# A change to a kernel

A Trainium2 kernel in raw Bass. Each change is traced through the code before it is run; then its result is given, and at the end why.

## The inputs

The reference program's inputs, by name, type and shape:

~~~text
x: float32 [6250, 128]
src: int32 [206250]
dst: int32 [206250]
edge_attr_48: float32 [206250, 48]
L0_gnn_w_self: float32 [128, 128]
L0_gnn_w_neigh: float32 [128, 128]
L0_gnn_b_neigh: float32 [128]
L1_gnn_Wl: float32 [128, 128]
L1_gnn_bl: float32 [128]
L1_gnn_Wr: float32 [128, 128]
L1_gnn_gn_weight: float32 [128]
L1_gnn_gn_bias: float32 [128]
L1_gnn_mean_scale: float32 [128]
L2_gnn_W: float32 [3, 128, 128]
L2_gnn_att_src: float32 [3, 4, 32]
L2_gnn_att_dst: float32 [3, 4, 32]
L2_gnn_bias: float32 [3, 128]
L3_gnn_u: float32 [64, 16]
L3_gnn_W1: float32 [288, 256]
L3_gnn_b1: float32 [256]
L3_gnn_W2: float32 [256, 128]
L3_gnn_b2: float32 [128]
~~~

## The kernel

This version passes the check below. Parts that the changes do not touch are left out, as marked.

~~~python
from collections import namedtuple
from contextlib import ExitStack
import concourse.bass as bass
from concourse import mybir
P = 128
D = 128
HEADS = 4
HC = D // HEADS
HW = HC + 1
AW = HEADS * HW
ROW = AW + HEADS
LAYERS = 3
EA = 48
UD = 16
HID = 256
ROUND = 8
GROUP = 32
RG = GROUP // ROUND
TG = 7
SD_W = 2 * P + 4
EPS = 1e-5
SLOPE = 0.2
FAR = -1.0e30
EDGE_FAR = -3.0e38
F32 = mybir.dt.float32
I32 = mybir.dt.int32
BF16 = mybir.dt.bfloat16
ALU = mybir.AluOpType
ACT = mybir.ActivationFunctionType
AX = mybir.AxisListType
DVE_E = mybir.EngineType.DVE
PE_E = mybir.EngineType.PE
BOUNDED = "tile indices are clamped to the last tile when the table is made"
Geometry = namedtuple("Geometry", "nodes edges tiles chunks slots blocks rows groups")
def geometry(nodes, edges):
    tiles = -(-nodes // (P * TG)) * TG
    chunks = -(-edges // P)
    slots = -(-(chunks + tiles - 1) // (2 * GROUP)) * 2 * GROUP
    blocks = slots // P if slots % P == 0 else slots // P + 1
    return Geometry(nodes=nodes, edges=edges, tiles=tiles, chunks=chunks, slots=slots,
                    blocks=blocks, rows=blocks * P, groups=slots // GROUP)
def build_graph_network(nc, g, a, out):
    NT, NS, NB, NR, NG = g.tiles, g.slots, g.blocks, g.rows, g.groups
    NTG = NT // TG
    FREE_BANKS = 4
    FREE = 1
    table = nc.dram_tensor("row_table", [NT * P, ROW], F32).ap()
    slot_first = nc.dram_tensor("slot_first", [NR, 1], F32).ap()
    change_rows = nc.dram_tensor("change_rows", [NR, P + 1], F32).ap()
    slot_masks = nc.dram_tensor("slot_masks", [3, NR + GROUP], F32).ap()
    new_segment = nc.dram_tensor("new_segment", [NR * P], F32).ap()
    same_segment = nc.dram_tensor("same_segment", [NR * P], F32).ap()
    edge_stats = nc.dram_tensor("edge_stats", [NR * P, 2 * EA], F32).ap()
    with ExitStack() as ctx:
        def sb(name, shape, dt=F32):
            return ctx.enter_context(nc.sbuf_tensor(name, shape, dt))
        def sem(name):
            return ctx.enter_context(nc.semaphore(name))
        def sems(stage, names):
            return namedtuple(stage, names)(*[sem(f"{stage}_{n}") for n in names.split()])
        ctx.enter_context(nc.allow_non_contiguous_dma(reason="tables of indices, a few KB"))
        bank = ctx.enter_context(nc.psum_tensor("bank", [P, 8, 512], F32))
        X = sb("X", [P, NT, D])
        H = sb("H", [P, NT, ROW])
        acc = sb("acc", [P, NT * ROW])
        dst_local = sb("dst_local", [P, NR + 2 * GROUP])
        src_of = sb("src_of", [P, NR + 2 * GROUP])
        last_edge = sb("last_edge", [P, NR + 2 * GROUP], BF16)
        offsets = sb("offsets", [64, NR + 2 * GROUP], I32)
        dst_score = sb("dst_score", [P, NT * HEADS])
        gathered = sb("gathered", [P, 2 * GROUP, ROW])
        pick = sb("pick", [P, GROUP, P])
        staged_idx = sb("staged_idx", [P, 2 * GROUP], I32)
        node_stat = sb("node_stat", [P, 6, NT])
# ... lines 75 to 77 left out
        ident = sb("ident", [P, P])
        col_index = sb("col_index", [P, P])
        tri = sb("tri", [P, P])
        tri_strict = sb("tri_strict", [P, P])
        ones = sb("ones", [P, P])
        part_index = sb("part_index", [P, 1])
# ... lines 84 to 96 left out
        WEIGHTS = 2 * LAYERS * HEADS + 18 + LAYERS
        GW = TG * D
        scratch_mem = sb("scratch", [P, 6 * GW + 3 * TG * EA])
        def over(start, parts, *shape):
            size = 1
            for n in shape:
                size *= n
            v = scratch_mem[0:parts, start:start + size]
            return v.rearrange("p (a b) -> p a b", a=shape[0]) if len(shape) == 2 else v
# ... lines 106 to 119 left out
        raw, score, prob = (over(3584 + n * P, P, HEADS, GROUP) for n in range(3))
        masks = sb("masks", [HEADS, 2, 3, GROUP + 1])
        carry_f = sb("carry_f", [HEADS, GROUP + 1])
        carry_b = sb("carry_b", [HEADS, GROUP + 1])
        cross = sb("cross", [HEADS, 2, GROUP])
        pick_t = sb("pick_t", [P, 2, 4, P])
        log_scale = sb("log_scale", [1, HEADS])
        old_scale = sb("old_scale", [P, HEADS])
        acc_f = acc[:, :]
        sd_row = acc_f[:, 0:NB * SD_W].bitcast(I32).rearrange("p (k c) -> p k c", k=NB)
        dst_row = acc_f[:, NB * SD_W:NB * (SD_W + P + 1)].rearrange("p (k c) -> p k c", k=NB)
        big = gathered[:, :, :].rearrange("p a b -> p (a b)")
        def part(n):
            return big[:, n * NB * P:(n + 1) * NB * P]
# ... lines 134 to 140 left out
        pick_f = pick[:, :, :].rearrange("p a b -> p (a b)")
        flag_a = pick_f[:, 0:NB * P].rearrange("p (k c) -> p k c", k=NB)
        flag_b = pick_f[:, NB * P:2 * NB * P].rearrange("p (k c) -> p k c", k=NB)
        change_keep = pick_f[:, 0:NB * (P + 1)].rearrange("p (k c) -> p k c", k=NB)
        masks_row = big[0:1, 0:3 * (NR + GROUP)].rearrange("p (m n) -> p m n", m=3)
        line_a, line_b, line_c, line_d = (acc[0:1, n * NR:(n + 1) * NR] for n in range(4))
        edge_cmp = part(1).bitcast(I32).rearrange("p (k c) -> p k c", k=NB)
        tile_cols = over(0, P, NB, 33)
# ... lines 149 to 158 left out
        iota_i = sb("iota_i", [P, P], I32)
        iota_s = sb("iota_s", [P, 1 + NB], I32)
        acc_t = acc[:, :].rearrange("p (t w) -> p t w", w=ROW)
        score_t = dst_score[:, :].rearrange("p (t h) -> p t h", h=HEADS)
        rows_a = bank[:, 0:4, :].rearrange("p a b -> p (a b)")
        rows_b = bank[:, 4:8, :].rearrange("p a b -> p (a b)")
        pre = sems("pre", "x_loaded weights_loaded tables_loaded zeroed iota const counted prefixed placed spread "
                          "firsts_stored indexed rows_gathered firsts_gathered split turned_a copied_a turned_b "
                          "copied_b edge_flags flags_stored changes changes_stored w_turned w_copied w_made w_kept "
                          "ends_turned masks_ready masks_stored tail_zeroed")
        dve_tick = sem("vector_tick")
# ... lines 170 to 176 left out
                        "stats_gathered hid_bias")
        mean = sems("mean", "staged gathered0 gathered1 gathered2 gathered3 picked loaded0 loaded1 turned "
                            "scanned turned_back copied stored0 stored1 summed added")
        att = sems("att", "staged picked turned copied dst_scored summed added flags0 flags1 "
                          "scored score_rows firsts ends crossed cross_rows maxima max_back shifted prob "
                          "log_scale scale_rows scale weighted used")
        att_gathered = [[sem(f"att{n}_gathered{b}") for b in range(2)] for n in range(LAYERS)]
# ... lines 184 to 187 left out
        RNG = GROUP // ROUND
        ROUNDS = NS // ROUND
        PAIRS = NG // 2
        MEAN_W = D + 1
        QG = GROUP // 4
        block = ctx.enter_context(nc.Block())
        @block.sync
        def _(sp):
# ... lines 196 to 236 left out
            sp.wait_ge(pre.changes, 1)
            sp.dma_start(change_rows.rearrange("(k q) e -> q k e", q=P), change_keep
                         ).then_inc(pre.changes_stored, 16)
            sp.wait_ge(pre.masks_ready, 1)
            sp.dma_start(slot_masks.unsqueeze(0), masks_row).then_inc(pre.masks_stored, 16)
            with sp.Fori(0, NTG) as i:
                sp.wait_ge(n0.rows, i + 1)
# ... lines 244 to 272 left out
                             H[:, bass.ds(i * TG, TG), :]).then_inc(n2.stored, 16)
            sp.wait_ge(pre.changes_stored, 16)
            sp.wait_ge(pre.masks_stored, 16)
            sp.sem_inc(att.used, FREE)
            for n in range(LAYERS):
                with sp.Fori(0, PAIRS) as it:
                    for b in range(2):
                        sp.wait_ge(att.used, n * NG + it * 2 + b + FREE)
                        slot = it * (2 * GROUP) + b * GROUP
# ... lines 282 to 285 left out
                        sp.dma_start(masks[:, b, :, :],
                                     slot_masks[:, bass.ds(slot, GROUP + 1)].unsqueeze(0)
                                     .to_broadcast([HEADS, 3, GROUP + 1])).then_inc(att_flags[b], 16)
                if n < LAYERS - 1:
                    with sp.Fori(0, NTG) as i:
                        sp.wait_ge(n3.rows, n * NTG + i + 1)
                        sp.dma_start(table.rearrange("(t p) w -> p t w", p=P)[:, bass.ds(i * TG, TG), :],
# ... lines 293 to 315 left out
            def mean_gathers(n):
                with pool.Fori(0, NG) as it:
                    for q in range(RNG):
                        pool.wait_ge(mean.staged, n * (ROUNDS + RNG - 1) + it * RNG + q + 1)
                        pool.sem_inc(tick, 1)
                        for k in range(q * ROUND, (q + 1) * ROUND):
                            pool.indirect_dma_start(gathered[:, k, :], None, table,
                                                    bass.IndirectOffsetOnAxis(staged_idx[:, k:k + 1], 0)
                                                    ).then_inc(mean_gathered[q], 16)
# ... lines 325 to 356 left out
        def _(act):
            def turned_copy(src, dst, wait, count, done):
                act.wait_ge(wait, count)
                nc.scalar.copy(dst, src).then_inc(done, 1)
            def square_root(s, base):
                with act.Fori(0, NTG) as i:
                    act.wait_ge(s.var, base + i + 1)
                    nc.scalar.activation(small[:, 2, :], small[:, 1, :], ACT.Sqrt).then_inc(s.root, 1)
# ... lines 365 to 368 left out
            def stage(n, r, q):
                nc.scalar.copy(staged_idx[:, q * ROUND:(q + 1) * ROUND],
                               src_of[:, bass.ds(r * ROUND, ROUND)] if not isinstance(r, int) else
                               src_of[:, r * ROUND:(r + 1) * ROUND]).then_inc(mean.staged, 1)
# ... lines 373 to 393 left out
            def stores_landed(eng, n):
                for b in range(2):
                    eng.wait_ge(mean_stored[b], 16 * ((n + 1) * (ROUNDS // 2) + FREE))
# ... lines 397 to 415 left out
            def att_copies(s, k):
                with act.Fori(0, NTG) as i:
                    act.wait_ge(s.var, k + i + 1)
            with act.Fori(0, NTG) as i:
                act.wait_ge(n2.var, i + 1)
                nc.scalar.activation(small[:, 2, :], small[:, 1, :], ACT.Sqrt).then_inc(n2.root, 1)
                act.wait_ge(n2.turned2, i + 1)
                nc.scalar.copy(tr_a[:, :, :], bank[:, 0:TG, 0:P]).then_inc(n2.copied2, 1)
            for n in range(LAYERS):
                for b in range(2):
                    nc.scalar.copy(staged_idx[:, b * GROUP:(b + 1) * GROUP],
                                   src_of[:, b * GROUP:(b + 1) * GROUP]).then_inc(att.staged, 1)
                def copy_picks(base):
                    for j in range(GROUP // 4):
                        act.wait_ge(att.turned, base + j + 1)
                        act.wait_ge(att.dst_scored, base + j + 1)
                        nc.scalar.copy(pick_t[:, j % 2, :, :].rearrange("p k e -> p (k e)"),
                                       bank[:, j % 2, :]).then_inc(att.copied, 1)
                if n == 0:
                    act.sem_inc(att.dst_scored, 2)
                copy_picks(n * (NG + 1) * QG)
                with act.Fori(0, PAIRS) as it:
                    for b in range(2):
                        act.wait_ge(att_gathered[n][b], 16 * GROUP + it * (16 * GROUP))
# ... lines 440 to 444 left out
                        act.wait_ge(att.scale_rows, n * NG + it * 2 + b + 1)
                        nc.scalar.activation(old_scale[:, :], bank[:, 5, 128:128 + HEADS], ACT.Exp
                                             ).then_inc(att.scale, 1)
                        copy_picks(n * (NG + 1) * QG + (b + 1) * QG + it * (2 * QG))
                with act.Fori(0, NTG) as i:
                    act.wait_ge(n3.scored, n * 2 * NTG + i * 2 + 1)
                    nc.scalar.activation(selfs[:, 3:5, :, :], selfs[:, 3:5, :, :], ACT.Exp).then_inc(n3.weights, 1)
# ... lines 452 to 469 left out
        def _(pe):
# ... lines 471 to 540 left out
            def banks_left(n):
                pe.wait_ge(mean.copied, (n + 1) * ROUNDS + FREE)
                pe.wait_ge(mean.added, FREE_BANKS + (n + 1) * NS)
# ... lines 544 to 567 left out
            def table_rows(ready, turned, copied, product, i, base, n):
                pe.wait_ge(ready, base + i + 1)
                for t in range(TG):
                    mm = pe.transpose(bank[:, t, 0:P], xn[:, t, :], ident[:, :])
                mm.then_inc(turned, 1)
                pe.wait_ge(copied, base + i + 1)
                for t in range(TG):
                    mm = pe.matmul(bank[:, t, P:2 * P + 2 * HEADS], tr_a[:, t, :], w_att[:, n, :],
                                   start=True, stop=True)
                mm.then_inc(product, 1)
            with pe.Fori(0, NTG) as i:
                table_rows(n2.next, n2.turned2, n2.copied2, n2.product2, i, 0, 0)
            for n in range(LAYERS):
                def turn_picks(j, base, base_round):
                    if j % 2 == 0:
                        pe.wait_ge(att.picked, base_round + j // 2 + 1)
                    pe.wait_ge(att.copied, base + j + 1)
                    for k in range(4):
                        mm = pe.transpose(bank[:, j % 2, k * P:(k + 1) * P], pick[:, 4 * j + k, :], ident[:, :])
                    mm.then_inc(att.turned, 1)
                def score_quarter(j, slot, base):
                    _, at = nc.values_load_multi_w_load_instructions(
                        offsets[32:33, bass.ds(slot + 4 * j, 4)], engines=[PE_E], min_val=0,
                        max_val=(NT - 1) * HEADS, skip_runtime_bounds_check_because=BOUNDED)
                    pe.wait_ge(att.copied, base + j + 3)
                    for k in range(4):
                        c = (4 * j + k) * HEADS
                        mm = pe.matmul(bank[:, 2, c:c + HEADS], pick_t[:, j % 2, k, :],
                                       dst_score[:, bass.ds(at[k], HEADS)], start=True, stop=True)
                    mm.then_inc(att.dst_scored, 1)
                if n == 0:
                    pe.sem_inc(att.copied, 2)
                    pe.sem_inc(att.added, FREE_BANKS)
                for j in range(QG + 1):
                    if j < QG:
                        turn_picks(j, n * (NG + 1) * QG, n * (NG + 1) * RNG)
                    if j:
                        score_quarter(j - 1, 0, n * (NG + 1) * QG)
                with pe.Fori(0, PAIRS) as it:
                    for b in range(2):
                        done = n * NG + it * 2 + b
# ... lines 609 to 626 left out
                            mm = pe.transpose(bank[:, 4, h * GROUP:(h + 1) * GROUP],
                                              seg_m[:, h * P:(h + 1) * P], ident[0:GROUP, 0:GROUP])
                        mm.then_inc(att.max_back, 1)
                        pe.wait_ge(att.log_scale, done + 1)
                        pe.matmul(bank[:, 5, 128:128 + HEADS], pick[0:1, 0, :], log_scale[:, :],
                                  start=True, stop=True).then_inc(att.scale_rows, 1)
                        next_slot = it * (2 * GROUP) + (b + 1) * GROUP
                        next_base = n * (NG + 1) * QG + it * (2 * QG) + (b + 1) * QG
                        next_round = n * (NG + 1) * RNG + it * (2 * RNG) + (b + 1) * RNG
                        for q in range(RNG + 1):
                            if q < RNG:
                                pe.wait_ge(att.weighted, n * NG * RNG + it * (2 * RNG) + b * RNG + q + 1)
                            for k in range(q * ROUND, min(q + 1, RNG) * ROUND):
                                pe.wait_ge(att.added, n * NS + it * (2 * GROUP) + b * GROUP + k + 1)
                                pe.matmul(bank[:, 4 + k % 4, 0:ROW], pick[:, k, :], gathered[:, b * GROUP + k, :],
                                          start=True, stop=True).then_inc(att.summed, 1)
                            if q:
                                for j in (2 * q - 2, 2 * q - 1):
                                    turn_picks(j, next_base, next_round)
                                    if j:
                                        score_quarter(j - 1, next_slot, next_base)
                        score_quarter(QG - 1, next_slot, next_base)
                if n < LAYERS - 1:
                    with pe.Fori(0, NTG) as i:
                        table_rows(n3.next, n3.turned, n3.copied, n3.product, i, n * NTG, n + 1)
# ... lines 652 to 677 left out
        def _(dve):
            def then(*_):
                dve.drain()
# ... lines 681 to 766 left out
            dve.tensor_tensor(dst_row[:, :, 0:P], dst_row[:, :, 0:P], tmp.unsqueeze(2).to_broadcast([P, NB, P]),
                              ALU.subtract)
            dve.memset(tile_cols[:, :, :], 0.0)
            then()
            dve.tensor_copy(tile_cols[:, :, 0], tile_of)
            dve.tensor_copy(tile_cols[:, :, 32], tile_of).then_inc(pre.split, 1)
            dve.memset(dst_local[:, NR:], -1.0)
            dve.memset(src_of[:, NR:], 0.0)
            dve.memset(last_edge[:, NR:], 0.0)
            dve.memset(offsets[:, :], 0).then_inc(pre.tail_zeroed, 1)
            then()
            dve.wait_ge(pre.turned_b, 2 * NB)
            dve.tensor_copy(last_edge[:, 0:NR], rows_a[:, 0:NR]).then_inc(pre.copied_b, 1)
            dve.tensor_scalar(offsets[0:1, 0:NR], rows_b[0:1, 0:NR], float(ROW), None, ALU.mult)
            dve.tensor_scalar(offsets[32:33, 0:NR], rows_b[32:33, 0:NR], float(HEADS), None, ALU.mult
                              ).then_inc(pre.copied_b, 1)
            dve.wait_ge(pre.ends_turned, 2 * NB)
            dve.memset(masks_row, FAR)
# ... lines 785 to 804 left out
            dve.tensor_tensor(b1[:, :], b1[:, :], bank[:, 7, 0:2], ALU.add).then_inc(pre.w_kept, 1)
            dve.wait_ge(pre.x_loaded, 16)
            dve.wait_ge(pre.changes_stored, 16)
            then()
            dve.memset(H[:, :, D:ROW], 1.0)
            with dve.Fori(0, NTG) as i:
                layer_norm(X[:, bass.ds(i * TG, TG), :], H[:, bass.ds(i * TG, TG), 0:D], n0, i + 1
# ... lines 812 to 816 left out
            def build_picks(where, slot):
                return dve.tensor_tensor(pick[:, where:where + ROUND, :],
                                         dst_local[:, bass.ds(slot, ROUND)].unsqueeze(2).to_broadcast([P, ROUND, P]),
                                         col_index[:, :].unsqueeze(1).to_broadcast([P, ROUND, P]), ALU.is_equal)
            def add_sums(s, slot, base, k0, width):
                for k in range(k0, k0 + ROUND):
                    if k % 4 == 0:
                        _, at = nc.values_load_multi_w_load_instructions(
                            offsets[0:1, bass.ds(slot + k, 4)], engines=[DVE_E], min_val=0, max_val=(NT - 1) * ROW,
                            skip_runtime_bounds_check_because=BOUNDED)
                    row = acc[:, bass.ds(at[k % 4], width)]
                    dve.wait_ge(s.summed, base + k + 1)
                    dve.tensor_tensor(row, row, bank[:, 4 + k % 4, 0:width], ALU.add).then_inc(s.added, 1)
                    then()
            def mean_vector(n):
                if n == 0:
                    dve.sem_inc(mean.turned_back, FREE)
                with dve.Fori(0, NG) as it:
                    for q in range(RNG):
                        r = n * ROUNDS + q
                        build_picks(q * ROUND, it * GROUP + q * ROUND).then_inc(mean.picked, 1)
                        dve.wait_ge(mean.turned, it * RNG + r + 1)
                        dve.wait_ge(mean.turned_back, it * RNG + r + FREE)
                        for c in range(2):
                            scan = dve.tensor_tensor_scan(
                                ea_scan[:, c * 512:(c + 1) * 512], ea_flag[:, q % 2, c * 512:(c + 1) * 512],
                                bank[0:EA, c, :], ea_scan[:, 1023 - 512 * c:1024 - 512 * c],
                                ALU.add if n == 0 else ALU.mult, ALU.max if n == 0 else ALU.add)
                            if c == 0:
                                then()
                        scan.then_inc(mean.scanned, 1)
                        add_sums(mean, it * GROUP, n * NS + it * GROUP + FREE, q * ROUND, MEAN_W)
            def stores_landed(n):
                for b in range(2):
                    dve.wait_ge(mean_stored[b], 16 * ((n + 1) * (ROUNDS // 2) + FREE))
                dve.wait_ge(mean.turned_back, (n + 1) * ROUNDS + FREE)
# ... lines 853 to 876 left out
            def mean_of(i):
                dve.tensor_tensor(sq[:, :, :], acc_t[:, bass.ds(i * TG, TG), 0:D],
                                  inv_degree[:, bass.ds(i * TG, TG)].unsqueeze(2).to_broadcast([P, TG, D]), ALU.mult)
                return dve.tensor_copy(xn[:, :, :], H[:, bass.ds(i * TG, TG), 0:D])
# ... lines 881 to 929 left out
            def write_rows(i, n):
                rows = H[:, bass.ds(i * TG, TG), :]
                head_rows = rows[:, :, 0:AW].rearrange("p t (h c) -> p t h c", h=HEADS)
                dve.sem_inc(dve_tick, 1)
                dve.tensor_copy(head_rows[:, :, :, 0:HC],
                                bank[:, 0:TG, P:2 * P].rearrange("p t (h c) -> p t h c", h=HEADS))
                dve.tensor_copy(head_rows[:, :, :, HC], ones[:, 0:TG * HEADS].rearrange("p (t h) -> p t h", t=TG))
                dve.tensor_copy(score_t[:, bass.ds(i * TG, TG), :], bank[:, 0:TG, 2 * P + HEADS:2 * P + 2 * HEADS])
                return dve.tensor_copy(rows[:, :, AW:ROW], bank[:, 0:TG, 2 * P:2 * P + HEADS])
            with dve.Fori(0, NTG) as i:
                x_group = X[:, bass.ds(i * TG, TG), :]
# ... lines 941 to 960 left out
            for n in range(LAYERS):
                if n:
                    dve.memset(acc[:, :], 0.0)
                dve.memset(carry_f[:, :], FAR)
                dve.memset(carry_b[:, :], FAR)
                for q in range(RNG):
                    build_picks(q * ROUND, q * ROUND).then_inc(att.picked, 1)
                with dve.Fori(0, PAIRS) as it:
                    for b in range(2):
                        done = n * NG + it * 2 + b
                        slot = it * (2 * GROUP) + b * GROUP
                        rows = gathered[:, b * GROUP:(b + 1) * GROUP, :]
                        dve.wait_ge(att_gathered[n][b], 16 * GROUP + it * (16 * GROUP))
                        dve.wait_ge(att.dst_scored, 2 + n * (NG + 1) * QG + it * (2 * QG) + (b + 1) * QG)
                        dve.tensor_tensor(raw[:, :, :], rows[:, :, AW:ROW].rearrange("p s h -> p h s"), edp, ALU.add)
                        then()
                        dve.scalar_tensor_tensor(out=score[:, :, :], in0=raw[:, :, :], scalar=SLOPE,
# ... lines 978 to 991 left out
                        dve.tensor_tensor(cross[:, 0, :], carry_f[:, 0:GROUP], masks[:, b, 0, 0:GROUP], ALU.add)
                        dve.tensor_tensor(cross[:, 1, :], carry_b[:, 1:GROUP + 1], masks[:, b, 0, 1:GROUP + 1],
                                          ALU.add).then_inc(att.crossed, 1)
                        then()
                        dve.tensor_copy(carry_f[:, 0:1], carry_f[:, GROUP:GROUP + 1])
                        dve.wait_ge(att.cross_rows, done + 1)
                        dve.tensor_copy(cross_rows[:, :], bank[0:GROUP, 5, 64:72])
# ... lines 999 to 1006 left out
                        then()
                        dve.tensor_tensor_scan(seg_m[:, ::-1], end_flag[:, b, ::-1], seg_f[:, ::-1], FAR,
                                               ALU.add, ALU.max).then_inc(att.maxima, 1)
                        dve.wait_ge(att.max_back, done + 1)
                        dve.tensor_tensor(score[:, :, :], score[:, :, :], back, ALU.subtract
                                          ).then_inc(att.shifted, 1)
                        dve.tensor_tensor(log_scale[:, :], cross_rows[0:1, 0:HEADS], bank[0:1, 4, 0:P:GROUP],
# ... lines 1014 to 1018 left out
                            offsets[0:1, bass.ds(slot, 1)], engines=[DVE_E], min_val=0, max_val=(NT - 1) * ROW,
                            skip_runtime_bounds_check_because=BOUNDED)
                        dve.wait_ge(att.scale, done + 1)
                        first = acc[:, bass.ds(at[0], AW)].rearrange("p (h c) -> p h c", h=HEADS)
                        dve.tensor_tensor(first, first, old_scale[:, :].unsqueeze(2).to_broadcast([P, HEADS, HW]),
                                          ALU.mult).then_inc(att.used, 1)
                        dve.wait_ge(att.prob, done + 1)
                        for q in range(RNG + 1):
                            if q < RNG:
                                part_rows = rows[:, q * ROUND:(q + 1) * ROUND, 0:AW].rearrange(
                                    "p s (h c) -> p s h c", h=HEADS)
                                dve.tensor_tensor(part_rows, part_rows,
                                                  prob[:, :, q * ROUND:(q + 1) * ROUND].rearrange("p h s -> p s h")
                                                  .unsqueeze(3).to_broadcast([P, ROUND, HEADS, HW]), ALU.mult
                                                  ).then_inc(att.weighted, 1)
                            if q:
                                add_sums(att, slot, 2 * GROUP + n * NS + slot, (q - 1) * ROUND, ROW)
                                build_picks((q - 1) * ROUND, slot + GROUP + (q - 1) * ROUND).then_inc(att.picked, 1)
                with dve.Fori(0, NTG) as i:
                    k = n * 2 * NTG + i * 2
                    own = H[:, bass.ds(i * TG, TG), :]
# ... lines 1040 to 1054 left out
                    def heads(v):
                        return v[:, :, 0:AW].rearrange("p t (h c) -> p t h c", h=HEADS)
# ... lines 1057 to 1100 left out
_ARGS = ["x", "chunks", "dst_line", "edge_attr", "w_self", "w_neigh", "b_neigh", "w_l", "w_r", "b_l", "gn_weight",
         "gn_bias", "mean_scale", "w_att", "att_src", "att_dst", "att_bias", "u", "w1", "b1", "w2", "b2"]
def kernel(x, src, dst, edge_attr_48, L0_gnn_w_self, L0_gnn_w_neigh, L0_gnn_b_neigh, L1_gnn_Wl, L1_gnn_bl,
# ... lines 1104 to 1109 left out
    def padded(v, length, value):
        v = np.asarray(v)
        return np.concatenate([v, np.full((length - v.shape[0],) + v.shape[1:], value, v.dtype)])
# ... lines 1113 to 1130 left out
    for name in _ARGS:
        v = np.ascontiguousarray(arrays[name])
        feeds[f"in_{name}"] = v
        aps[name] = nc.dram_tensor(f"in_{name}", v.shape, mybir.dt.from_np(v.dtype), kind="ExternalInput").ap()
    out = nc.dram_tensor("out_x", (g.tiles * P, D), F32, kind="ExternalOutput").ap()
# ... lines 1136 to 1139 left out
~~~

## The check

Each version is built for the chip and then run in the instruction-level simulator with its race detector on. The run must end, and the outputs must be finite and agree with the reference within bounds. A version can fail by a data race, a semaphore race, a deadlock, NaN or inf, wrong values, a read of memory that it has not written, or a refusal by the build. The simulator fills memory that was never written with NaN and refuses most reads of bytes that still belong to an earlier tile.

## Change 1, to the kernel above

~~~diff
--- before.py
+++ after.py
@@ -20,6 +20,8 @@
 SD_W = 2 * P + 4
 EPS = 1e-5
 SLOPE = 0.2
+PARTS = 3
+LEAD = 4
 FAR = -1.0e30
 EDGE_FAR = -3.0e38
 F32 = mybir.dt.float32
@@ -47,6 +49,7 @@
     table = nc.dram_tensor("row_table", [NT * P, ROW], F32).ap()
     slot_first = nc.dram_tensor("slot_first", [NR, 1], F32).ap()
     change_rows = nc.dram_tensor("change_rows", [NR, P + 1], F32).ap()
+    dst_rows = nc.dram_tensor("dst_rows", [NR + GROUP, P], BF16).ap()
     slot_masks = nc.dram_tensor("slot_masks", [3, NR + GROUP], F32).ap()
     new_segment = nc.dram_tensor("new_segment", [NR * P], F32).ap()
     same_segment = nc.dram_tensor("same_segment", [NR * P], F32).ap()
@@ -68,6 +71,7 @@
         last_edge = sb("last_edge", [P, NR + 2 * GROUP], BF16)
         offsets = sb("offsets", [64, NR + 2 * GROUP], I32)
         dst_score = sb("dst_score", [P, NT * HEADS])
+        dst_parts = sb("dst_parts", [P, NT * PARTS * HEADS], BF16)
         gathered = sb("gathered", [P, 2 * GROUP, ROW])
         pick = sb("pick", [P, GROUP, P])
         staged_idx = sb("staged_idx", [P, 2 * GROUP], I32)
@@ -122,7 +126,8 @@
         carry_f = sb("carry_f", [HEADS, GROUP + 1])
         carry_b = sb("carry_b", [HEADS, GROUP + 1])
         cross = sb("cross", [HEADS, 2, GROUP])
-        pick_t = sb("pick_t", [P, 2, 4, P])
+        pick_t = scratch_mem[:, 3968:3968 + GROUP * P // 2].bitcast(BF16).rearrange("p (k e) -> p k e", k=GROUP)
+        pick_dist = sb("pick_dist", [P, ROUND, P], BF16)
         log_scale = sb("log_scale", [1, HEADS])
         old_scale = sb("old_scale", [P, HEADS])
         acc_f = acc[:, :]
@@ -142,6 +147,9 @@
         flag_a = pick_f[:, 0:NB * P].rearrange("p (k c) -> p k c", k=NB)
         flag_b = pick_f[:, NB * P:2 * NB * P].rearrange("p (k c) -> p k c", k=NB)
         change_keep = pick_f[:, 0:NB * (P + 1)].rearrange("p (k c) -> p k c", k=NB)
+        half = NB * (P + 1) + P
+        dst_bf = pick_f[:, half:half + NB * P // 2].bitcast(BF16).rearrange("p (k c) -> p k c", k=NB)
+        dst_tail = pick_f[0:GROUP, half + NB * P // 2:half + (NB + 1) * P // 2].bitcast(BF16)
         masks_row = big[0:1, 0:3 * (NR + GROUP)].rearrange("p (m n) -> p m n", m=3)
         line_a, line_b, line_c, line_d = (acc[0:1, n * NR:(n + 1) * NR] for n in range(4))
         edge_cmp = part(1).bitcast(I32).rearrange("p (k c) -> p k c", k=NB)
@@ -159,11 +167,12 @@
         iota_i = sb("iota_i", [P, P], I32)
         iota_s = sb("iota_s", [P, 1 + NB], I32)
         acc_t = acc[:, :].rearrange("p (t w) -> p t w", w=ROW)
+        parts_t = dst_parts[:, :].rearrange("p (t m h) -> p t m h", m=PARTS, h=HEADS)
         score_t = dst_score[:, :].rearrange("p (t h) -> p t h", h=HEADS)
         rows_a = bank[:, 0:4, :].rearrange("p a b -> p (a b)")
         rows_b = bank[:, 4:8, :].rearrange("p a b -> p (a b)")
         pre = sems("pre", "x_loaded weights_loaded tables_loaded zeroed iota const counted prefixed placed spread "
-                          "firsts_stored indexed rows_gathered firsts_gathered split turned_a copied_a turned_b "
+                          "firsts_stored dst_kept dst_stored indexed rows_gathered firsts_gathered split turned_a copied_a turned_b "
                           "copied_b edge_flags flags_stored changes changes_stored w_turned w_copied w_made w_kept "
                           "ends_turned masks_ready masks_stored tail_zeroed")
         dve_tick = sem("vector_tick")
@@ -177,7 +186,7 @@
                         "stats_gathered hid_bias")
         mean = sems("mean", "staged gathered0 gathered1 gathered2 gathered3 picked loaded0 loaded1 turned "
                             "scanned turned_back copied stored0 stored1 summed added")
-        att = sems("att", "staged picked turned copied dst_scored summed added flags0 flags1 "
+        att = sems("att", "staged picked rows_loaded turned dst_scored summed added flags0 flags1 "
                           "scored score_rows firsts ends crossed cross_rows maxima max_back shifted prob "
                           "log_scale scale_rows scale weighted used")
         att_gathered = [[sem(f"att{n}_gathered{b}") for b in range(2)] for n in range(LAYERS)]
@@ -237,6 +246,9 @@
             sp.wait_ge(pre.changes, 1)
             sp.dma_start(change_rows.rearrange("(k q) e -> q k e", q=P), change_keep
                          ).then_inc(pre.changes_stored, 16)
+            sp.wait_ge(pre.dst_kept, 1)
+            sp.dma_start(dst_rows[0:NR, :].rearrange("(k q) e -> q k e", q=P), dst_bf).then_inc(pre.dst_stored, 16)
+            sp.dma_start(dst_rows[NR:NR + GROUP, :], dst_tail).then_inc(pre.dst_stored, 16)
             sp.wait_ge(pre.masks_ready, 1)
             sp.dma_start(slot_masks.unsqueeze(0), masks_row).then_inc(pre.masks_stored, 16)
             with sp.Fori(0, NTG) as i:
@@ -273,8 +285,13 @@
                              H[:, bass.ds(i * TG, TG), :]).then_inc(n2.stored, 16)
             sp.wait_ge(pre.changes_stored, 16)
             sp.wait_ge(pre.masks_stored, 16)
+            sp.wait_ge(pre.dst_stored, 32)
+            def load_dst(slot):
+                sp.dma_start(pick_t, dst_rows[bass.ds(slot, GROUP), :].unsqueeze(0).to_broadcast([P, GROUP, P])
+                             ).then_inc(att.rows_loaded, 16)
             sp.sem_inc(att.used, FREE)
             for n in range(LAYERS):
+                load_dst(0)
                 with sp.Fori(0, PAIRS) as it:
                     for b in range(2):
                         sp.wait_ge(att.used, n * NG + it * 2 + b + FREE)
@@ -286,6 +303,8 @@
                         sp.dma_start(masks[:, b, :, :],
                                      slot_masks[:, bass.ds(slot, GROUP + 1)].unsqueeze(0)
                                      .to_broadcast([HEADS, 3, GROUP + 1])).then_inc(att_flags[b], 16)
+                        sp.wait_ge(att.dst_scored, n * (NG + 1) + it * 2 + b + 1)
+                        load_dst(slot + GROUP)
                 if n < LAYERS - 1:
                     with sp.Fori(0, NTG) as i:
                         sp.wait_ge(n3.rows, n * NTG + i + 1)
@@ -421,19 +440,20 @@
                 nc.scalar.activation(small[:, 2, :], small[:, 1, :], ACT.Sqrt).then_inc(n2.root, 1)
                 act.wait_ge(n2.turned2, i + 1)
                 nc.scalar.copy(tr_a[:, :, :], bank[:, 0:TG, 0:P]).then_inc(n2.copied2, 1)
+            def act_picks(where, slot):
+                act.drain()
+                for k in range(ROUND):
+                    nc.scalar.activation(pick_dist[:, k, :], col_index[:, :], ACT.Abs, scale=-1.0,
+                                         bias=dst_local[:, bass.ds(slot + k, 1)])
+                act.drain()
+                nc.scalar.activation(pick[:, where:where + ROUND, :], pick_dist[:, :, :], ACT.Relu, scale=-1.0,
+                                     bias=ones[:, 0:1]).then_inc(att.picked, 1)
             for n in range(LAYERS):
                 for b in range(2):
                     nc.scalar.copy(staged_idx[:, b * GROUP:(b + 1) * GROUP],
                                    src_of[:, b * GROUP:(b + 1) * GROUP]).then_inc(att.staged, 1)
-                def copy_picks(base):
-                    for j in range(GROUP // 4):
-                        act.wait_ge(att.turned, base + j + 1)
-                        act.wait_ge(att.dst_scored, base + j + 1)
-                        nc.scalar.copy(pick_t[:, j % 2, :, :].rearrange("p k e -> p (k e)"),
-                                       bank[:, j % 2, :]).then_inc(att.copied, 1)
-                if n == 0:
-                    act.sem_inc(att.dst_scored, 2)
-                copy_picks(n * (NG + 1) * QG)
+                for q in range(RNG):
+                    act_picks(q * ROUND, q * ROUND)
                 with act.Fori(0, PAIRS) as it:
                     for b in range(2):
                         act.wait_ge(att_gathered[n][b], 16 * GROUP + it * (16 * GROUP))
@@ -445,7 +465,10 @@
                         act.wait_ge(att.scale_rows, n * NG + it * 2 + b + 1)
                         nc.scalar.activation(old_scale[:, :], bank[:, 5, 128:128 + HEADS], ACT.Exp
                                              ).then_inc(att.scale, 1)
-                        copy_picks(n * (NG + 1) * QG + (b + 1) * QG + it * (2 * QG))
+                        slot = it * (2 * GROUP) + (b + 1) * GROUP
+                        for q in range(RNG):
+                            act.wait_ge(att.summed, 2 * GROUP + n * NS + slot - GROUP + (q + 1) * ROUND)
+                            act_picks(q * ROUND, slot + q * ROUND)
                 with act.Fori(0, NTG) as i:
                     act.wait_ge(n3.scored, n * 2 * NTG + i * 2 + 1)
                     nc.scalar.activation(selfs[:, 3:5, :, :], selfs[:, 3:5, :, :], ACT.Exp).then_inc(n3.weights, 1)
@@ -578,31 +601,22 @@
             with pe.Fori(0, NTG) as i:
                 table_rows(n2.next, n2.turned2, n2.copied2, n2.product2, i, 0, 0)
             for n in range(LAYERS):
-                def turn_picks(j, base, base_round):
-                    if j % 2 == 0:
-                        pe.wait_ge(att.picked, base_round + j // 2 + 1)
-                    pe.wait_ge(att.copied, base + j + 1)
-                    for k in range(4):
-                        mm = pe.transpose(bank[:, j % 2, k * P:(k + 1) * P], pick[:, 4 * j + k, :], ident[:, :])
-                    mm.then_inc(att.turned, 1)
-                def score_quarter(j, slot, base):
+                def score_quarter(j, slot):
                     _, at = nc.values_load_multi_w_load_instructions(
                         offsets[32:33, bass.ds(slot + 4 * j, 4)], engines=[PE_E], min_val=0,
-                        max_val=(NT - 1) * HEADS, skip_runtime_bounds_check_because=BOUNDED)
-                    pe.wait_ge(att.copied, base + j + 3)
-                    for k in range(4):
-                        c = (4 * j + k) * HEADS
-                        mm = pe.matmul(bank[:, 2, c:c + HEADS], pick_t[:, j % 2, k, :],
-                                       dst_score[:, bass.ds(at[k], HEADS)], start=True, stop=True)
-                    mm.then_inc(att.dst_scored, 1)
+                        max_val=(NT - 1) * PARTS * HEADS, skip_runtime_bounds_check_because=BOUNDED)
+                    for k in range(4 * j, 4 * j + 4):
+                        for part_no in range(PARTS):
+                            mm = pe.matmul(bank[:, 2, k * HEADS:(k + 1) * HEADS], pick_t[:, k, :],
+                                           dst_parts[:, bass.ds(at[k % 4] + part_no * HEADS, HEADS)],
+                                           start=part_no == 0, stop=part_no == PARTS - 1)
+                    if j == QG - 1:
+                        mm.then_inc(att.dst_scored, 1)
                 if n == 0:
-                    pe.sem_inc(att.copied, 2)
                     pe.sem_inc(att.added, FREE_BANKS)
-                for j in range(QG + 1):
-                    if j < QG:
-                        turn_picks(j, n * (NG + 1) * QG, n * (NG + 1) * RNG)
-                    if j:
-                        score_quarter(j - 1, 0, n * (NG + 1) * QG)
+                pe.wait_ge(att.turned, n * 2 * (NG + 1) + 2)
+                for j in range(QG):
+                    score_quarter(j, 0)
                 with pe.Fori(0, PAIRS) as it:
                     for b in range(2):
                         done = n * NG + it * 2 + b
@@ -630,22 +644,17 @@
                         pe.wait_ge(att.log_scale, done + 1)
                         pe.matmul(bank[:, 5, 128:128 + HEADS], pick[0:1, 0, :], log_scale[:, :],
                                   start=True, stop=True).then_inc(att.scale_rows, 1)
-                        next_slot = it * (2 * GROUP) + (b + 1) * GROUP
-                        next_base = n * (NG + 1) * QG + it * (2 * QG) + (b + 1) * QG
-                        next_round = n * (NG + 1) * RNG + it * (2 * RNG) + (b + 1) * RNG
-                        for q in range(RNG + 1):
-                            if q < RNG:
-                                pe.wait_ge(att.weighted, n * NG * RNG + it * (2 * RNG) + b * RNG + q + 1)
-                            for k in range(q * ROUND, min(q + 1, RNG) * ROUND):
-                                pe.wait_ge(att.added, n * NS + it * (2 * GROUP) + b * GROUP + k + 1)
-                                pe.matmul(bank[:, 4 + k % 4, 0:ROW], pick[:, k, :], gathered[:, b * GROUP + k, :],
-                                          start=True, stop=True).then_inc(att.summed, 1)
-                            if q:
-                                for j in (2 * q - 2, 2 * q - 1):
-                                    turn_picks(j, next_base, next_round)
-                                    if j:
-                                        score_quarter(j - 1, next_slot, next_base)
-                        score_quarter(QG - 1, next_slot, next_base)
+                        pe.wait_ge(att.picked, n * (NG + 1) * RNG + it * (2 * RNG) + (b + 1) * RNG)
+                        for k in range(GROUP):
+                            first = n * NS + it * (2 * GROUP) + b * GROUP
+                            pe.wait_ge(att.weighted, first + k + 1)
+                            pe.wait_ge(att.added, first + k + 1)
+                            pe.matmul(bank[:, 4 + k % 4, 0:ROW], pick[:, k, :], gathered[:, b * GROUP + k, :],
+                                      start=True, stop=True).then_inc(att.summed, 1)
+                            if k == 3:
+                                pe.wait_ge(att.turned, n * 2 * (NG + 1) + it * 4 + 2 * (b + 2))
+                            if k % 4 == 3:
+                                score_quarter(k // 4, it * (2 * GROUP) + (b + 1) * GROUP)
                 if n < LAYERS - 1:
                     with pe.Fori(0, NTG) as i:
                         table_rows(n3.next, n3.turned, n3.copied, n3.product, i, n * NTG, n + 1)
@@ -767,9 +776,11 @@
             dve.tensor_tensor(dst_row[:, :, 0:P], dst_row[:, :, 0:P], tmp.unsqueeze(2).to_broadcast([P, NB, P]),
                               ALU.subtract)
             dve.memset(tile_cols[:, :, :], 0.0)
+            dve.memset(dst_tail, -1.0)
             then()
             dve.tensor_copy(tile_cols[:, :, 0], tile_of)
             dve.tensor_copy(tile_cols[:, :, 32], tile_of).then_inc(pre.split, 1)
+            dve.tensor_copy(dst_bf, dst_row[:, :, 0:P]).then_inc(pre.dst_kept, 1)
             dve.memset(dst_local[:, NR:], -1.0)
             dve.memset(src_of[:, NR:], 0.0)
             dve.memset(last_edge[:, NR:], 0.0)
@@ -778,7 +789,7 @@
             dve.wait_ge(pre.turned_b, 2 * NB)
             dve.tensor_copy(last_edge[:, 0:NR], rows_a[:, 0:NR]).then_inc(pre.copied_b, 1)
             dve.tensor_scalar(offsets[0:1, 0:NR], rows_b[0:1, 0:NR], float(ROW), None, ALU.mult)
-            dve.tensor_scalar(offsets[32:33, 0:NR], rows_b[32:33, 0:NR], float(HEADS), None, ALU.mult
+            dve.tensor_scalar(offsets[32:33, 0:NR], rows_b[32:33, 0:NR], float(PARTS * HEADS), None, ALU.mult
                               ).then_inc(pre.copied_b, 1)
             dve.wait_ge(pre.ends_turned, 2 * NB)
             dve.memset(masks_row, FAR)
@@ -805,6 +816,7 @@
             dve.tensor_tensor(b1[:, :], b1[:, :], bank[:, 7, 0:2], ALU.add).then_inc(pre.w_kept, 1)
             dve.wait_ge(pre.x_loaded, 16)
             dve.wait_ge(pre.changes_stored, 16)
+            dve.wait_ge(pre.dst_stored, 32)
             then()
             dve.memset(H[:, :, D:ROW], 1.0)
             with dve.Fori(0, NTG) as i:
@@ -828,6 +840,17 @@
                     dve.wait_ge(s.summed, base + k + 1)
                     dve.tensor_tensor(row, row, bank[:, 4 + k % 4, 0:width], ALU.add).then_inc(s.added, 1)
                     then()
+            def add_sum(slot, summed, added, k):
+                if k % 4 == 0:
+                    _, at = nc.values_load_multi_w_load_instructions(
+                        offsets[0:1, bass.ds(slot + k, 4)], engines=[DVE_E], min_val=0, max_val=(NT - 1) * ROW,
+                        skip_runtime_bounds_check_because=BOUNDED)
+                    tile_at[:] = at
+                row = acc[:, bass.ds(tile_at[k % 4], ROW)]
+                dve.wait_ge(att.added, added + k)
+                dve.wait_ge(att.summed, summed + k + 1)
+                dve.tensor_tensor(row, row, bank[:, 4 + k % 4, 0:ROW], ALU.add).then_inc(att.added, 1)
+            tile_at = [None] * 4
             def mean_vector(n):
                 if n == 0:
                     dve.sem_inc(mean.turned_back, FREE)
@@ -934,7 +957,16 @@
                 dve.tensor_copy(head_rows[:, :, :, 0:HC],
                                 bank[:, 0:TG, P:2 * P].rearrange("p t (h c) -> p t h c", h=HEADS))
                 dve.tensor_copy(head_rows[:, :, :, HC], ones[:, 0:TG * HEADS].rearrange("p (t h) -> p t h", t=TG))
-                dve.tensor_copy(score_t[:, bass.ds(i * TG, TG), :], bank[:, 0:TG, 2 * P + HEADS:2 * P + 2 * HEADS])
+                dst_scores = bank[:, 0:TG, 2 * P + HEADS:2 * P + 2 * HEADS]
+                rest = selfs[:, 0, :, :]
+                dve.tensor_copy(score_t[:, bass.ds(i * TG, TG), :], dst_scores)
+                dve.tensor_copy(parts_t[:, bass.ds(i * TG, TG), 0, :], dst_scores)
+                for part_no in range(1, PARTS):
+                    then()
+                    dve.tensor_tensor(rest, rest if part_no > 1 else dst_scores,
+                                      parts_t[:, bass.ds(i * TG, TG), part_no - 1, :], ALU.subtract)
+                    then()
+                    dve.tensor_copy(parts_t[:, bass.ds(i * TG, TG), part_no, :], rest)
                 return dve.tensor_copy(rows[:, :, AW:ROW], bank[:, 0:TG, 2 * P:2 * P + HEADS])
             with dve.Fori(0, NTG) as i:
                 x_group = X[:, bass.ds(i * TG, TG), :]
@@ -963,15 +995,20 @@
                     dve.memset(acc[:, :], 0.0)
                 dve.memset(carry_f[:, :], FAR)
                 dve.memset(carry_b[:, :], FAR)
-                for q in range(RNG):
-                    build_picks(q * ROUND, q * ROUND).then_inc(att.picked, 1)
+                def build_pick_t(part_no):
+                    ks = slice(part_no * GROUP // 2, (part_no + 1) * GROUP // 2)
+                    dve.tensor_scalar(pick_t[:, ks, :], pick_t[:, ks, :], part_index[:, 0:1], None,
+                                      ALU.is_equal).then_inc(att.turned, 1)
+                dve.wait_ge(att.rows_loaded, 16 * (n * (NG + 1) + 1))
+                for part_no in range(2):
+                    build_pick_t(part_no)
                 with dve.Fori(0, PAIRS) as it:
                     for b in range(2):
                         done = n * NG + it * 2 + b
                         slot = it * (2 * GROUP) + b * GROUP
                         rows = gathered[:, b * GROUP:(b + 1) * GROUP, :]
                         dve.wait_ge(att_gathered[n][b], 16 * GROUP + it * (16 * GROUP))
-                        dve.wait_ge(att.dst_scored, 2 + n * (NG + 1) * QG + it * (2 * QG) + (b + 1) * QG)
+                        dve.wait_ge(att.dst_scored, n * (NG + 1) + it * 2 + b + 1)
                         dve.tensor_tensor(raw[:, :, :], rows[:, :, AW:ROW].rearrange("p s h -> p h s"), edp, ALU.add)
                         then()
                         dve.scalar_tensor_tensor(out=score[:, :, :], in0=raw[:, :, :], scalar=SLOPE,
@@ -992,6 +1029,9 @@
                         dve.tensor_tensor(cross[:, 0, :], carry_f[:, 0:GROUP], masks[:, b, 0, 0:GROUP], ALU.add)
                         dve.tensor_tensor(cross[:, 1, :], carry_b[:, 1:GROUP + 1], masks[:, b, 0, 1:GROUP + 1],
                                           ALU.add).then_inc(att.crossed, 1)
+                        dve.wait_ge(att.rows_loaded, 16 * (n * (NG + 1) + b + 2) + it * 32)
+                        dve.wait_ge(att.dst_scored, n * (NG + 1) + it * 2 + b + 1)
+                        build_pick_t(0)
                         then()
                         dve.tensor_copy(carry_f[:, 0:1], carry_f[:, GROUP:GROUP + 1])
                         dve.wait_ge(att.cross_rows, done + 1)
@@ -1007,6 +1047,7 @@
                         then()
                         dve.tensor_tensor_scan(seg_m[:, ::-1], end_flag[:, b, ::-1], seg_f[:, ::-1], FAR,
                                                ALU.add, ALU.max).then_inc(att.maxima, 1)
+                        build_pick_t(1)
                         dve.wait_ge(att.max_back, done + 1)
                         dve.tensor_tensor(score[:, :, :], score[:, :, :], back, ALU.subtract
                                           ).then_inc(att.shifted, 1)
@@ -1019,21 +1060,23 @@
                             offsets[0:1, bass.ds(slot, 1)], engines=[DVE_E], min_val=0, max_val=(NT - 1) * ROW,
                             skip_runtime_bounds_check_because=BOUNDED)
                         dve.wait_ge(att.scale, done + 1)
+                        dve.wait_ge(att.added, FREE_BANKS + n * NS + slot)
                         first = acc[:, bass.ds(at[0], AW)].rearrange("p (h c) -> p h c", h=HEADS)
                         dve.tensor_tensor(first, first, old_scale[:, :].unsqueeze(2).to_broadcast([P, HEADS, HW]),
                                           ALU.mult).then_inc(att.used, 1)
                         dve.wait_ge(att.prob, done + 1)
-                        for q in range(RNG + 1):
-                            if q < RNG:
-                                part_rows = rows[:, q * ROUND:(q + 1) * ROUND, 0:AW].rearrange(
-                                    "p s (h c) -> p s h c", h=HEADS)
+                        for k in range(GROUP + LEAD):
+                            if k < GROUP:
+                                part_rows = rows[:, k, 0:AW].rearrange("p (h c) -> p h c", h=HEADS)
                                 dve.tensor_tensor(part_rows, part_rows,
-                                                  prob[:, :, q * ROUND:(q + 1) * ROUND].rearrange("p h s -> p s h")
-                                                  .unsqueeze(3).to_broadcast([P, ROUND, HEADS, HW]), ALU.mult
-                                                  ).then_inc(att.weighted, 1)
-                            if q:
-                                add_sums(att, slot, 2 * GROUP + n * NS + slot, (q - 1) * ROUND, ROW)
-                                build_picks((q - 1) * ROUND, slot + GROUP + (q - 1) * ROUND).then_inc(att.picked, 1)
+                                                  prob[:, :, k].unsqueeze(2).to_broadcast([P, HEADS, HW]),
+                                                  ALU.mult).then_inc(att.weighted, 1)
+                            if k == LEAD:
+                                dve.wait_ge(att.used, done + 1 + FREE)
+                                dve.sem_inc(dve_tick, 1)
+                            if k >= LEAD:
+                                add_sum(slot, 2 * GROUP + n * NS + slot, FREE_BANKS + n * NS + slot, k - LEAD)
+                dve.wait_ge(att.added, FREE_BANKS + (n + 1) * NS)
                 with dve.Fori(0, NTG) as i:
                     k = n * 2 * NTG + i * 2
                     own = H[:, bass.ds(i * TG, TG), :]
~~~

### Trace

**Step 1. Inventory, in diff order.**
- Constants: PARTS=3, LEAD=4.
- DRAM: `dst_rows` [NR+32,128] bf16.
- SBUF: `dst_parts` bf16. `pick_t` becomes a bf16 view of scratch floats 3968..6016. `pick_dist` is bf16. `dst_bf` and `dst_tail` are views of `pick`.
- Semaphores: `dst_kept`, `dst_stored` and `rows_loaded` added; `att.copied` removed.
- sync: stores `dst_rows`; `load_dst` per group, gated by `att.dst_scored`.
- scalar: `copy_picks` removed; `act_picks` now writes `pick` and increments `att.picked`.
- tensor: `turn_picks` removed; `score_quarter` makes three bf16 matmuls per slot into bank 2; sums wait on `picked`, `weighted` and `added` per k.
- vector: `dst_bf`/`dst_tail` writes, offset factor 12, `add_sum`, the three-way split in `write_rows`, `build_pick_t`, the LEAD pipeline.

**Step 2. Preparation of `dst_rows`.** NR must fit `rows_a` (2048 columns), so NB is at most 16. `half` is then 16·129+128 = 2192 floats; `dst_bf` ends at 3216 and `dst_tail` at 3280, inside the 4096 floats of `pick`. `change_keep` ends at 2064, below `half`. `flag_b` overlaps, but its writes are left out. The subtract is followed by `then()` before the `dst_bf` copy. Two stores of 16 each meet `dve.wait_ge(pre.dst_stored, 32)` and the matching sync wait. The last load reads `dst_rows[NS:NS+32]`, within NR+32 rows. These parts hold.

**Step 3. Is the new `pick_t` loaded and turned in order?** With n=0: `load_dst(0)` gives `rows_loaded` 16; DVE builds both halves, `turned` 2; PE waits for 2, scores eight quarters, `dst_scored` 1. Sync in group 0 waits for 1 and loads slot 32, giving 32; DVE waits 16·(0+0+2)=32. PE at k=3 waits `turned` 4. Group 1 uses 48 and 6. At the last group, `dst_scored` NG admits the last load, and the layer ends at NG+1 scores and 2(NG+1) turns. Layer 1 starts from those bases. Only one load is in flight at a time, so the shared semaphore is unambiguous.

**Step 4. Operands and bank 2.** Both matmul operands are bf16. The three parts of one slot are accumulated consecutively, so a later `start=True` in bank 2 clears bits only of finished groups. DVE reads bank 2 before producing `weighted`, and PE rewrites it only after `weighted`. The subtract in `write_rows` has one PSUM input, and each dependent pair has `then()` between. Offsets scaled by 12 match the `parts_t` layout.

**Step 5. Does the LEAD pipeline lock?** In layer 0, group 0, PE k=0 needs `weighted` 1 and `added` 1 (FREE_BANKS gives 4). DVE weights k=0..4 before add 0. PE k=4 needs `added` 5, which add 0 supplies. At k=31 PE needs `added` 32, from add 27. DVE's final trips k=32..35 only add. Each add waits `added >= FREE_BANKS + slot + k`, so two adds to one accumulator row are ordered even without a drain. The `old_scale` multiply is ordered by `used >= done + 1 + FREE`. No cycle appears.

**Step 6. Does ACT overwrite `pick` too soon?** After group 0, `act_picks(0, 32)` waits `summed` 2·32+0+8 = 72, the count once matmuls 0..7 finish on the existing base of 64. The write-after-read side for the sum matmuls closes.

**Step 7. Does every PE read of `pick` follow the ACT write?** There are two reads. The sums follow `pe.wait_ge(att.picked, ... + (b + 1) * RNG)`. The other precedes that wait:

`pe.wait_ge(att.log_scale, done + 1)`
`pe.matmul(bank[:, 5, 128:128 + HEADS], pick[0:1, 0, :], log_scale[:, :], ...)`

Before the change, `turn_picks` for the same group had already waited on `att.picked`. That wait went away with the function. The new initial PE section waits only `att.turned` 2, raised by DVE on `pick_t`, a different buffer with no ACT involvement.

**Step 8. Could another chain order it?** Take layer 0, group 0. ACT stages both index buffers and only then runs `act_picks(0, 0)`, so `att_gathered` implies the staging copies alone. DVE then goes through scores, crossing, maxima and `shifted` to `log_scale`. The printed DVE waits on this path are gathered, `dst_scored`, `rows_loaded`, `cross_rows` and `max_back`, raised by DMA or PE. Its waits on ACT, `att.scale` and `att.prob`, come after `log_scale`. PE can therefore reach `pick[0:1, 0, :]` with `picked` at 0 while ACT writes `pick[:, 0:8, :]`.

**Step 9. A middle group.** For group 1, ACT writes `pick` slots 0..7 after `summed` 72, late in its group 0 trip. Group 1's gather indices do not depend on those picks. DVE's `scale` and `prob` waits in group 0 precede them. PE's last `picked` wait was 4, for group 0; it needs 8 only after the scale matmul. The same gap repeats in every group. Lines 440-444 and 609-626 are partly left out; the printed waits give no edge. The separate instruction streams are ordered only by semaphores, as the Trainium skill's architecture overview states, so ACT's usual lead in time is not an order.

**Step 10. End of a layer.** PE's last `score_quarter(7)` follows sum 31 and reads scratch-backed `pick_t`. DVE waits only for `added` before entering the n3 loop, with no printed wait for `dst_scored` NG+1. Whether n3 writes floats 3968..6016 before another PE handshake depends on lines left out, so this remains a second possible race.

**Step 11. Weighing.** Counts, the LEAD pipeline, the bf16 splitting and the `dst_rows` transfers close. The scale matmul's read of ACT-written `pick` has lost its `att.picked` wait, in the first attention group and in later ones. The race detector should meet this before outputs are compared. Forecast: a data race on SBUF `pick`, with the scratch overlap behind it.

Verdict before the run: it fails with a data race (chance of passing: 8 in 100).

### Result

The version failed with a data race.

~~~text
RaceCondition: Single-core race (core 0)
READ(pick) without proper synchronization with prior op WRITE(pick) which is Activation instruction #1331, but this READ is only synchronized with Activation instructions through #1321.
Prior Instruction I-2106 : ACT Activation out=[dt.float32@pick_set:[[4096, 128], [1, 1024]]] in=[dt.bfloat16@pick_dist_set:[[1024, 128], [1, 1024]], dt.float32@ones_set:[[128, 128], [1, 1]], -1, 0] func=ActivationFunctionType.Relu  update:S[att_picked]++1
Current Instruction I-5378 :  PE Matmult wait:S[att_log_scale]>=R[PE_tmp_5356] out=[dt.float32@bank_set+2688:[[4096, 128], [1, 4]]] in=[dt.float32@log_scale_set:[[4, 1], [1, 4]], dt.float32@pick_set:[[4096, 1], [1, 128]]] start_tensor_calc=True stop_tensor_calc=True tile_size=(32, 128) tile_position=(0, 0)  update:S[att_scale_rows]++1
~~~

## Trying a fix

Step 7 found it: PE I-5378 reads `pick` after only `att_log_scale`, while Relu I-2106, Activation #1331, lies beyond #1321. The existing `att.picked` wait must precede that matmul. Step 10's possible race gets a layer-end wait for `att.dst_scored` before scratch may be reused.

~~~diff
--- before.py
+++ after.py
@@ -642,8 +642,8 @@
                                               seg_m[:, h * P:(h + 1) * P], ident[0:GROUP, 0:GROUP])
                         mm.then_inc(att.max_back, 1)
+                        pe.wait_ge(att.picked, n * (NG + 1) * RNG + it * (2 * RNG) + (b + 1) * RNG)
                         pe.wait_ge(att.log_scale, done + 1)
                         pe.matmul(bank[:, 5, 128:128 + HEADS], pick[0:1, 0, :], log_scale[:, :],
                                   start=True, stop=True).then_inc(att.scale_rows, 1)
-                        pe.wait_ge(att.picked, n * (NG + 1) * RNG + it * (2 * RNG) + (b + 1) * RNG)
                         for k in range(GROUP):
                             first = n * NS + it * (2 * GROUP) + b * GROUP
@@ -1078,4 +1078,5 @@
                                 add_sum(slot, 2 * GROUP + n * NS + slot, FREE_BANKS + n * NS + slot, k - LEAD)
                 dve.wait_ge(att.added, FREE_BANKS + (n + 1) * NS)
+                dve.wait_ge(att.dst_scored, (n + 1) * (NG + 1))
                 with dve.Fori(0, NTG) as i:
                     k = n * 2 * NTG + i * 2
~~~

The moved wait reaches 4 for the first group and 8 for the second, counts that ACT raises from the prelude and from the previous group's sums, so no cycle arises. `dst_scored` rises NG + 1 times a layer, which meets the added DVE wait without help from DVE's later work. The remaining risk is another conflict in the scratch region or in left-out lines that the first race hid; the printed counts otherwise close. Chance of passing: 76 in 100.

The patched version passed the check.

The run confirms that the two hunks together pass; the patched version was not run on a chip. The moved `att.picked` wait cures the race. It asks slightly more than the scale matmul needs, since slot 0 is complete after the first of four rounds, and gives up that matmul's overlap with the later Relus. The `att.dst_scored` wait rests on a guess at left-out n3 lines; no run tested it alone, so its need is unproven.

## Why change 1 failed

In the kernel before the change, DVE built these picks itself before raising `log_scale`, and PE's `turn_picks` had also waited on `att.picked` for the same group. The deciding rule comes from the Trainium skill's architecture overview: engines run independently and only semaphores order them. A chip could therefore read old or half-written `pick` and scale the wrong nodes.

The trace in hindsight. The forecast was right. Step 7 decided it: the scale matmul had lost its `att.picked` wait. Steps 8 and 9, which showed that the printed `log_scale` chain gives no order after these ACT writes, hold as well.

The result settles step 9's doubt about left-out lines 440-444 and 609-626: for the reported pair they supply no sufficient edge. Step 10's second suspicion, the last `score_quarter` against the n3 loop, depends on unseen writes to scratch. The message does not settle it, and neither does the pass, because the patched version carries `dve.wait_ge(att.dst_scored, (n + 1) * (NG + 1))` and was not run without it. Step 6's base of 64 for `summed` agrees with the printed `add_sums(att, slot, 2 * GROUP + n * NS + slot, ...)`, but the increment that supplies it is not printed.

To carry over. When a buffer's writer moves to another engine, or a helper that holds a wait for it is deleted, list every remaining reader of that buffer, small side matmuls included. Check that each is ordered after the write it needs, by a wait on the writer's semaphore, by a chain of waits that starts after that write or, for a reader on the writer's own engine, by a wait or an explicit drain.
